# A change to a kernel

A Trainium2 kernel in raw Bass for eight cores. Each change is traced through the code before it is run; then its result is given, and at the end why.

## The inputs

The reference program's inputs, by name, type and shape, before any split over the cores:

~~~text
x: float32 [8, 128, 256]
ctx_2048: float32 [8, 128, 256]
mask_BxS2_bk0: bool [8, 128]
L0_xattn_W_qkv: float32 [768, 256]
L0_xattn_W_o: float32 [256, 256]
L0_xattn_beta_q: float32 []
L0_xattn_beta_k: float32 []
L0_xattn_gate: float32 []
L0_xattn_log_tau: float32 []
L0_ffn_gate_w: float32 [256, 8]
L0_ffn_w1: float32 [8, 256, 128]
L0_ffn_b1: float32 [8, 128]
L0_ffn_w2: float32 [8, 128, 256]
L0_ffn_b2: float32 [8, 256]
L0_ffn_shared_w1: float32 [256, 256]
L0_ffn_shared_b1: float32 [256]
L0_ffn_shared_w2: float32 [256, 256]
L0_ffn_shared_b2: float32 [256]
L1_xattn_Wq: float32 [256, 256]
L1_xattn_Wk: float32 [256, 256]
L1_xattn_Wv: float32 [256, 256]
L1_ffn_gate_w: float32 [8, 256]
L1_ffn_w1: float32 [8, 256, 176]
L1_ffn_w3: float32 [8, 256, 176]
L1_ffn_w2: float32 [8, 176, 256]
L1_ffn_sw1: float32 [256, 352]
L1_ffn_sw3: float32 [256, 352]
L1_ffn_sw2: float32 [352, 256]
L2_ffn_router_w: float32 [64, 256]
L2_ffn_gate_up_proj: float32 [64, 128, 256]
L2_ffn_down_proj: float32 [64, 256, 64]
L2_ffn_shared_gate_w: float32 [64, 256]
L2_ffn_shared_up_w: float32 [64, 256]
L2_ffn_shared_down_w: float32 [256, 64]
L2_ffn_shared_expert_gate_w: float32 [1, 256]
L3_xattn_Wh: float32 [2, 128, 128]
L3_xattn_wg_w: float32 [256, 256]
L3_xattn_wo_w: float32 [256, 256]
L3_xattn_gn_gamma: float32 [256]
L3_xattn_gn_beta: float32 [256]
L3_ffn_w_gate: float32 [256, 8]
L3_ffn_w_gate_up: float32 [8, 256, 256]
L3_ffn_w_down: float32 [8, 128, 256]
L3_ffn_w_sh_gate_up: float32 [256, 1024]
L3_ffn_w_sh_down: float32 [512, 256]
~~~

## The kernel

This version passes the check below. Parts that the changes do not touch are left out, as marked.

~~~python
from contextlib import ExitStack
import concourse.bass as bass
from concourse import mybir
F32 = mybir.dt.float32
F32R = mybir.dt.float32r
U8 = mybir.dt.uint8
ALU = mybir.AluOpType
ACT = mybir.ActivationFunctionType
AX = mybir.AxisListType
P = 128
D = 256
K = D // P
CORES = 8
B = 8
SQ = P // B
T = B * P
LN_EPS = 1e-5
RMS_EPS = 1e-6
GN_EPS = 1e-3
HEADS1 = 32
HD1 = D // HEADS1
G4 = 4 * HD1
GROUPS1 = D // G4
PAIR = 2 * SQ
STEP = 3 * SQ
HALF = HEADS1 // K
TASKS = [(0, 1, True), (1, 1, True), (2, 1, True), (4, 1, False), (3, 1, True), (5, 1, False), (6, 2, False)]
TASK_BANKS = [0, 1, 0, 4, 1, 0, 1]
SORT_TASKS, GAP_TASK, END_TASK = [0, 1, 2], 3, 4
TASKS_AFTER = [[5], [6]]
TURNS_AFTER = [[], [0], [1], [2], [3]]
SUMS_AFTER = {0: (0, 3), 2: (3, 6), 3: (6, 8)}
CLIP = 54
NEG = -3.0e38
class Ffn:
    def __init__(self, experts, unit, shared, gate_rows, top, up, act, widths, shared_last=False):
        self.experts, self.gate_rows, self.top, self.up, self.act = experts, gate_rows, top, up, act
        rows = [(unit, e) for e in range(experts)]
        rows = rows + [(shared, experts)] if shared_last else [(shared, None)] + rows
        edges = [sum(u for u, _ in rows[:i]) for i in range(len(rows) + 1)]
        self.groups, at = [], 0
        for width in widths:
            cut = [(max(a, at), min(b, at + width), e) for a, b, (_, e) in zip(edges, edges[1:], rows)]
            self.groups.append(Group(up, at, width, [(a - at, b - a, e) for a, b, e in cut if b > a]))
            at += width
        assert at == edges[-1]
class Group:
    def __init__(self, up, first, width, segments):
        self.up, self.first, self.width, self.segments = up, first, width, segments
        self.chunks = [(a, min(P, width - a)) for a in range(0, width, P)]
        self.down_at = up * K * width
        self.down_cols = len(self.chunks) * D
        self.cols = self.down_at + self.down_cols
FFN = [
    Ffn(8, 128, 256, 8, 2, 1, ACT.Gelu, [256, 512, 384, 128]),
    Ffn(8, 176, 352, 8, 2, 2, ACT.Silu, [352, 512, 512, 256, 128]),
    Ffn(64, 64, 64, 65, 8, 2, ACT.Silu, [512] * 7 + [384, 192], shared_last=True),
    Ffn(8, 128, 512, 8, 2, 2, ACT.Silu, [512, 512, 384, 128]),
]
GROUPS = [g for f in FFN for g in f.groups]
BASE = [sum(len(f.groups) for f in FFN[:n]) for n in range(len(FFN) + 1)]
MAXW = 512
UPW = max(g.down_at for g in GROUPS)
DOWNW = max(g.down_cols for g in GROUPS)
SPLIT0 = BASE[1]
POOL_SPLIT = [BASE[1], BASE[1] + 1]
UP_SLOTS, DOWN_SLOTS = 3, 4
HIGH_SLOTS = 3
WARM_START = 6
WARM_SUM = [0, 5, 3]
WARM_TURN = [0, 0, 5, 2, 0, 2, 3, 5]
WARM_TURNED = 1
WARM_QUERIES, WARM_WEIGHTS, WARM_GROUP_NORM = 1, 3, 8
WH_AT = 3 * K * D
WHT_AT = WH_AT + K * P
GATE_AT = []
_at = WHT_AT + K * P
for _f in FFN:
    GATE_AT.append(_at)
    _at += K * _f.gate_rows
REST_W = _at
F0_HIDDEN = sum(g.width for g in FFN[0].groups)
EARLY = 2 * K * D + 2 * K * D + F0_HIDDEN + 5 * B * HEADS1
SPLIT_BLOCKS = [2 * n + 1 for n in range(1, len(FFN))]
def program(nc, x_in, ident_in, coef_in, attn0_in, ctx_t, ctx_n, kv_in, rest_in, mask_in, b1_in, b2_in,
            gamma_in, beta_in, decay_in, headmask_in, w_in, out):
    with ExitStack() as ctx:
        def sb(name, shape, dt=F32):
            return ctx.enter_context(nc.sbuf_tensor(name, shape, dt))
        def sem(name):
            return ctx.enter_context(nc.semaphore(name))
        x = sb("x", [P, D])
        xn = sb("xn", [P, D])
        xt = sb("xt", [P, K, P])
        stat, mv = sb("stat", [P, 6]), sb("mv", [P, 2])
        var_eps, rstd, mhalf = sb("var_eps", [P, 1]), sb("rstd", [P, 1]), sb("mhalf", [P, 1])
# ... lines 97 to 99 left out
        def sb_early(name, shape):
            return early.enter_context(nc.sbuf_tensor(name, shape, F32))
# ... lines 102 to 107 left out
        with nc.sbuf_tensor("kf", [P, B, D], F32) as kf:
            pass
        wup_l1 = sb("wup_l1", [P, UPW], F32R)
        with nc.sbuf_tensor("kt", [P, K, T], F32) as kt:
# ... lines 112 to 115 left out
        ct = sb("ct", [P, K, T])
        cn = sb("cn", [P, B, D])
        rest_w = sb("rest_w", [P, REST_W])
# ... lines 119 to 134 left out
        with nc.sbuf_tensor("ksq", [P, B, D], F32) as ksq:
            pass
        v3 = sb("v3", [P, B, D])
# ... lines 138 to 142 left out
        with nc.sbuf_tensor("avn", [P, D], F32) as avn:
# ... lines 144 to 146 left out
        e1 = phase1.enter_context(nc.sbuf_tensor("e1", [P, 4, 512], F32))
        qx = phase1.enter_context(nc.sbuf_tensor("qx", [P, K, B // 2, HALF, 2 * SQ], F32))
# ... lines 149 to 151 left out
        wr, wgam, wbet, yn = sb("wr", [P, D]), sb("wgam", [P, D]), sb("wbet", [P, D]), sb("yn", [P, D])
# ... lines 153 to 157 left out
        ps = ctx.enter_context(nc.psum_tensor("ps", [P, 8, 512], F32))
# ... lines 159 to 175 left out
        v3_ps, v3_ready, diag_zero = sem("v3_ps"), sem("v3_ready"), sem("diag_zero")
# ... lines 177 to 183 left out
        vals_ps, sk_ready, mixed_out = sem("vals_ps"), sem("sk_ready"), [sem("mixed_out0"), sem("mixed_out1")]
# ... lines 185 to 193 left out
        wg_ps, wr_ready, wgb_ready, a_ps, a_ready, at_ps, ad_ready, o3_ps = (sem(n) for n in (
            "wg_ps", "wr_ready", "wgb_ready", "a_ps", "a_ready", "at_ps", "ad_ready", "o3_ps"))
        gn_ready, gnr_ready, y3_ready, y3t_ps = (sem(n) for n in ("gn_ready", "gnr_ready", "y3_ready", "y3t_ps"))
        y3t_ready = [sem("y3t_ready0"), sem("y3t_ready1")]
        def rest(n, k):
            return rest_w[:, (n * K + k) * D:(n * K + k + 1) * D]
        def router(n, k):
            a = GATE_AT[n] + k * FFN[n].gate_rows
            return rest_w[:, a:a + FFN[n].gate_rows]
        def up_parts(g):
            n = GROUPS[g].down_at
            return n // 2, n
        def lows(g):
            return len([i for i in range(SPLIT0, g + 1) if i not in POOL_SPLIT])
        def pool_lows(g):
            return len([i for i in range(SPLIT0, g + 1) if i in POOL_SPLIT])
        def row_spans(group):
            full = sum(P for _, size in group.chunks if size == P)
            spans = [(group.width - full, slice(full, full + P))] if full < group.width else []
            return spans + ([(P, slice(0, full))] if full else [])
        def xt_count(block):
            return block + 1 if block < 4 else block
        def keys(b):
            return slice(b * P, (b + 1) * P)
        def batches(j):
            b, n, _ = TASKS[j]
            return slice(b, b + n)
        def tasks_for(first, end):
            return max(j for j, (b, n, _) in enumerate(TASKS) if b < end and b + n > first) + 1
        def with_values(j):
            return len([t for t in TASKS[:j + 1] if t[2]])
        def own(windows):
            if len(windows.shape) == 3:
                return windows.rearrange("p k (b t) -> p k b t", t=STEP)[:, :, :, 0:SQ]
            return windows.rearrange("p (b t) -> p b t", t=STEP)[:, :, 0:SQ]
        def window(b):
            a = b * STEP - b % 2 * SQ
            return slice(a, a + PAIR)
        def pair(b):
            return slice(b // 2 * PAIR, (b // 2 + 1) * PAIR)
        UNITS = [(c, w) for c in range(K) for w in range(B // 2)]
        def mixed(c, r):
            return (rr[:, c, r, :, :].rearrange("p h (b t) -> p h b t", t=SQ),
                    ps[:, 4 + 2 * c + r, :].rearrange("p (b h t) -> p h b t", b=B, h=4))
        def unit_parts(u):
            return [slice(0, 1), slice(1, 2)] if u + 1 == len(UNITS) else [slice(0, 2)]
        def score_banks(u):
            return 2 * (u % 2)
        GATE_BANK, UP_BANK, HT_BANK, Y_BANK, X_BANK = 0, 2, 4, 6, 7
        Q_BANKS, AV_BANKS, Z_BANKS = [2, 5], [5, 3], [0, 3]
        TOKEN_BANKS = [UP_BANK, X_BANK]
        HEAD_BANKS, TURN_BANKS = [2, 5], [5, 1]
        block_ = ctx.enter_context(nc.Block())
        @block_.sync
        def _(sp):
# ... lines 249 to 252 left out
            for k in range(K):
                sp.dma_start(ct[:, k, :], ctx_t[k * P:(k + 1) * P, :]).then_inc(ld_ct[k], 16)
            for k in range(K):
                sp.dma_start(kv_w[:, k, :], kv_in[:, k * 2 * D:(k + 1) * 2 * D]).then_inc(ld_kv[k], 16)
            sp.dma_start(cn[:, :, :], ctx_n.rearrange("b p d -> p b d")).then_inc(ld_cn, 16)
            sp.dma_start(attn0_w[:, 1, :, :].rearrange("p k d -> p (k d)"), attn0_in[:, K * D:2 * K * D]).then_inc(ld_wo, 16)
            sp.dma_start(rest_w[:, :], rest_in).then_inc(ld_rest, 16)
            def load_up(g):
                n, last = GROUPS[g].down_at, g - UP_SLOTS
                if 0 <= last < SPLIT0:
                    sp.wait_ge(up_ps, last + 1)
                elif last in POOL_SPLIT:
                    sp.wait_ge(wup_rest, pool_lows(last))
                elif last >= SPLIT0:
                    sp.wait_ge(wup_lo, lows(last))
                sp.dma_start(up_ring[:, g % UP_SLOTS, 0:n], w_in[g][:, 0:n]).then_inc(up_loaded[g % UP_SLOTS], 16)
            def load_down(g):
                a, n, last = GROUPS[g].down_at, GROUPS[g].down_cols, g - DOWN_SLOTS
                if last >= 0:
                    sp.wait_ge(dn_ps, last + 1)
                sp.dma_start(down_ring[:, g % DOWN_SLOTS, 0:n], w_in[g][:, a:a + n]).then_inc(down_loaded[g % DOWN_SLOTS], 16)
# ... lines 274 to 296 left out
        SMALL = 16 * 7
        @block_.gpsimd
        def _(pool):
# ... lines 300 to 302 left out
            pool.memset(qd[:, :, :], 0.0).then_inc(diag_zero, 1)
            def power(block):
                pool.wait_ge(mv_ready, block + 1)
                pool.tensor_tensor(rstd[:, :], var_eps[:, :], mhalf[:, :], ALU.pow).then_inc(rstd_ready, 1)
            def key_squares(j):
                pool.wait_ge(kf_ready, j + 1)
                pool.tensor_tensor(ksq[:, batches(j), :], kf[:, batches(j), :], kf[:, batches(j), :], ALU.mult).then_inc(ksq_ready, 1)
# ... lines 310 to 317 left out
            def low_up(g):
                half, n = up_parts(g)
                for p, c in enumerate((slice(0, half), slice(half, n))):
                    pool.wait_ge(wup_hi, 2 * (g - SPLIT0) + 1 + p)
                    last = pool.tensor_tensor(wup_l[g % 2][:, c], up_ring[:, g % UP_SLOTS, c], wup_h[g % HIGH_SLOTS][:, c].bitcast(F32),
                                              ALU.subtract)
                last.then_inc(wup_rest, 1)
# ... lines 325 to 329 left out
            for block in (3, 4, 5, 6):
                power(block)
            pool.wait_ge(wr_ready, 1)
            pool.wait_ge(ld_small, SMALL)
            pool.tensor_tensor(wgam[:, :], wr[:, :], gam[:, :], ALU.mult).then_inc(wgb_ready, 1)
            pool.tensor_tensor(wbet[:, :], wr[:, :], bet[:, :], ALU.mult).then_inc(wgb_ready, 1)
            pool.wait_ge(gn_ready, 1)
            pool.tensor_tensor(rstd[:, :], var_eps[:, :], mhalf[:, :], ALU.pow).then_inc(gnr_ready, 1)
            power(7)
        @block_.tensor
        def _(pe):
            def stay_busy(steps, bank=X_BANK):
                for _ in range(steps):
                    pe.matmul(ps[:, bank, 0:P], spare[:, :], spare[:, :], start=True, stop=True)
            def turn(block):
                stay_busy(WARM_TURN[block], bank=UP_BANK + 1 if block == 2 else X_BANK)
                for k in range(K):
                    half = xn[:, k * P:(k + 1) * P]
                    pe.wait_ge(xn_ready, 2 * block + k + 1)
                    pe.transpose(ps[:, TOKEN_BANKS[k], 0:P], half, ident[:, :]).then_inc(xt_ps[k], 1)
                    if block in SPLIT_BLOCKS:
                        last = pe.transpose(ps[:, HT_BANK, k * P:(k + 1) * P], half, ident[:, :])
                if block in SPLIT_BLOCKS:
                    last.then_inc(xth_ps, 1)
                stay_busy(WARM_TURNED, bank=UP_BANK + 1)
            def tokens(block, k):
                pe.wait_ge(xt_ready[k], xt_count(block))
                return xt[:, k, :]
            def project(dst, w, source):
                for k in range(K):
                    last = pe.matmul(dst, source(k), w(k), start=k == 0, stop=k == K - 1)
                return last
            def own_products(dst, weights, moving, steps, ready=()):
                for k in range(steps):
                    if k:
                        for signal in ready:
                            pe.wait_ge(*signal)
                    for i in range(2):
                        for b in range(i, B, 2):
                            last = pe.matmul(dst(pair(b)), weights(k, window(b)), moving(k, b),
                                             start=i == 0 and k == 0, stop=i == 1 and k == steps - 1)
                return last
            def own_keys(bank, ready=()):
                return own_products(lambda rows: ps[rows, bank, 0:P], lambda k, c: qd[:, k, c],
                                    lambda k, b: ct[:, k, keys(b)], K, ready)
            def own_context(bank):
                return own_products(lambda rows: ps[rows, bank, 0:D], lambda _, c: ed[:, c], lambda _, b: cn[:, b, :], 1)
            def residual(block):
                if block:
                    pe.wait_ge(x_added, block)
                else:
                    pe.wait_ge(ld_x, 16)
                pe.matmul(ps[:, Y_BANK, 0:D], ident[:, :], x[:, :], start=True, stop=False)
# ... lines 383 to 396 left out
            def key_turns(w):
                pe.wait_ge(kf_ready, tasks_for(2 * w, 2 * w + 2))
                if w == 0:
                    pe.wait_ge(gt_ready, 1)
                else:
                    pe.wait_ge(kt_ready, w)
                for k in range(K):
                    for t in range(2):
                        last = pe.transpose(ps[:, X_BANK, (2 * k + t) * P:(2 * k + t + 1) * P],
                                            kf[:, 2 * w + t, k * P:(k + 1) * P], ident[:, :])
                last.then_inc(kt_ps, 1)
# ... lines 408 to 440 left out
            def up(g):
                group, slot = GROUPS[g], g % UP_SLOTS
                if g >= 2:
                    pe.wait_ge(h_ready, g - 1)
                if g < SPLIT0:
                    pe.wait_ge(up_loaded[slot], 16 * (g // UP_SLOTS + 1))
                    project(ps[:, UP_BANK + g % 2, 0:group.width],
                            lambda k: up_ring[:, slot, k * group.width:(k + 1) * group.width], lambda k: xt[:, k, :]).then_inc(up_ps, 1)
                    return
                i = g - SPLIT0
                pe.wait_ge(wup_hi, 2 * i + 2)
                if g in POOL_SPLIT:
                    pe.wait_ge(wup_rest, pool_lows(g))
                else:
                    pe.wait_ge(wup_lo, lows(g))
                high, low = wup_h[g % HIGH_SLOTS], wup_l[g % 2]
                parts = [(k, xt_h, half) for k in range(K) for half in (high, low)] + [(k, xt_l, high) for k in range(K)]
                for m in range(2):
                    dst = ps[:, (GATE_BANK, UP_BANK)[m] + g % 2, 0:group.width]
                    for p, (k, src, half) in enumerate(parts):
                        if g in BASE and m == 0 and src is xt_l:
                            pe.wait_ge(xl_ready, BASE.index(g))
                        a = (m * K + k) * group.width
                        last = pe.matmul(dst, src[:, k, :], half[:, a:a + group.width], start=p == 0, stop=p == len(parts) - 1)
                last.then_inc(up_ps, 1)
            def hidden_turn(g):
                pe.wait_ge(h_ready, g + 1)
                if g >= 2:
                    pe.wait_ge(ht_ready, g - 1)
                for a, size in GROUPS[g].chunks:
                    last = pe.transpose(ps[0:size, HT_BANK + g % 2, a:a + P], hid[:, g % 2, a:a + size], ident[:, :])
                last.then_inc(ht_ps, 1)
            def down(g, first, last_group):
                group, slot = GROUPS[g], g % DOWN_SLOTS
                pe.wait_ge(ht_ready, g + 1)
                pe.wait_ge(down_loaded[slot], 16 * (g // DOWN_SLOTS + 1))
                for c, (a, size) in enumerate(group.chunks):
                    last = pe.matmul(ps[:, Y_BANK, 0:D], ht[0:size, g % 2, a:a + P], down_ring[0:size, slot, c * D:(c + 1) * D],
                                     start=first and c == 0, stop=last_group and c == len(group.chunks) - 1)
                last.then_inc(dn_ps, 1)
            def experts(n):
                f, count, g0 = FFN[n], len(FFN[n].groups), BASE[n]
                if n == 2:
                    pe.wait_ge(v3_ready, 2)
                if n < 3:
                    stay_busy(WARM_SUM[n], bank=GATE_BANK)
                    residual(2 * n + 1)
                if n == 2:
                    pe.wait_ge(v3_ready, 4)
                turn(2 * n + 1)
                if n == 0:
                    pe.wait_ge(ld_rest, 16)
                project(ps[:, HT_BANK + 1, 0:f.gate_rows], lambda k: router(n, k), lambda k: tokens(2 * n + 1, k)).then_inc(lg_ps, 1)
                if n:
                    pe.wait_ge(xh_ready, n)
                for i in range(count + 2):
                    if i < count:
                        up(g0 + i)
                    if 1 <= i <= count:
                        hidden_turn(g0 + i - 1)
                    if n == 0 and i < len(TASKS_AFTER):
                        for j in TASKS_AFTER[i]:
                            keys_values(j)
                    if n == 0 and i == 0:
                        pe.wait_ge(gate_ready, 1)
                        pe.transpose(ps[0:f.experts + 1, X_BANK, 0:P], gates[:, 0:f.experts + 1], ident[:, :]).then_inc(gt_ps, 1)
                    if n == 0 and i == 1:
                        pe.wait_ge(ld_small, SMALL)
                        pe.wait_ge(gt_ready, 1)
                        pe.matmul(ps[:, Y_BANK, 0:D], gt[:, :], b2[:, :], start=False, stop=False)
                    if n == 0 and i < len(TURNS_AFTER):
                        for w in TURNS_AFTER[i]:
                            key_turns(w)
                    if i >= 2:
                        down(g0 + i - 2, n == 3 and i == 2, i == count + 1)
            def attend1():
                pe.wait_ge(kt_ready, B // 2)
                turn(2)
                project(ps[:, 2, 0:D], lambda k: rest(0, k), lambda k: tokens(2, k)).then_inc(q1_ps, 1)
                def values(b):
                    last = project(ps[:, 4 + (b - B // 2) // 2, b % 2 * D:(b % 2 + 1) * D], lambda k: kv_w[:, k, D:2 * D],
                                   lambda k: ct[:, k, keys(b)])
                    if b % 2:
                        last.then_inc(vals_ps, 1)
                for b in range(B // 2, B - 1):
                    values(b)
                stay_busy(WARM_QUERIES)
                pe.wait_ge(qn_ready, 1)
                for k in range(K):
                    last = pe.transpose(ps[:, Y_BANK, k * P:(k + 1) * P], qn[:, k * P:(k + 1) * P], ident[:, :])
                last.then_inc(qnt_ps, 1)
                values(B - 1)
                def scores(u):
                    c, w = UNITS[u]
                    pe.wait_ge(kt_ready, w + 1)
                    pe.wait_ge(qx_ready, u + 1)
                    if u >= 2:
                        pe.wait_ge(sk_ready, u - 1)
                    for t in range(2):
                        last = pe.matmul(ps[:, score_banks(u) + t, 0:HALF * SQ], kt[:, c, keys(2 * w + t)],
                                         qx[:, c, w, :, t * SQ:(t + 1) * SQ], start=True, stop=True)
                    last.then_inc(s1_ps, 1)
                def mix(u):
                    c, w = UNITS[u]
                    if u == 0:
                        pe.wait_ge(vo_ready, B // 2 + 2)
                    if u == len(UNITS) // 2:
                        pe.wait_ge(qx_ready, len(UNITS))
                    for t in range(2):
                        b = 2 * w + t
                        if t < len(unit_parts(u)):
                            pe.wait_ge(e1_ready, u + t + 1)
                        for r in range(2):
                            for s in range(2):
                                a = t * HALF * SQ + (2 * r + s) * 4 * SQ
                                last = pe.matmul(ps[2 * G4 * s:2 * G4 * (s + 1), 4 + 2 * c + r, b * 4 * SQ:(b + 1) * 4 * SQ],
                                                 vo[:, b, 4 * c + 2 * r + s, :], e1[:, u % 4, a:a + 4 * SQ],
                                                 start=True, stop=True)
                    last.then_inc(o1_ps, 1)
                def output_turn(c):
                    for r in range(2):
                        pe.wait_ge(mixed_out[r], c + 1)
                    for h in range(4):
                        for r in range(2):
                            last = pe.transpose(ps[:, 4 + 2 * c + h // 2, (h % 2 * 2 + r) * P:(h % 2 * 2 + r + 1) * P], rr[:, c, r, h, :],
                                                ident[:, :])
                    last.then_inc(rrt_ps, 1)
                for u in range(len(UNITS) + 2):
                    if u < len(UNITS):
                        scores(u)
                    if u >= 2:
                        mix(u - 2)
                output_turn(0)
                output_turn(1)
            def values3(b):
                for h in range(2):
                    at_ = (b % 2) * D + h * P
                    last = pe.matmul(ps[:, b // 2, at_:at_ + P], ct[:, h, keys(b)],
                                     rest_w[:, WH_AT + h * P:WH_AT + (h + 1) * P], start=True, stop=True)
                if b % 2:
                    last.then_inc(v3_ps, 1)
            def attend2():
                for b in range(4):
                    values3(b)
                turn(4)
                pe.wait_ge(qd_ready[0], 2)
                own_keys(4, ready=[(qd_ready[1], 2)]).then_inc(sc_ps, 1)
                for b in range(4, B):
                    values3(b)
                pe.wait_ge(ex_ready, 2)
                pe.transpose(ps[:, 5, 0:P], ex[:, :], ident[:, :]).then_inc(ept_ps, 1)
                stay_busy(WARM_WEIGHTS)
                pe.wait_ge(ed_ready, 2)
                own_context(Y_BANK).then_inc(y_ps, 1)
            def retain():
                for h in range(2):
                    wt = rest_w[:, WHT_AT + h * P:WHT_AT + (h + 1) * P]
                    last = pe.matmul(ps[:, 5, h * P:(h + 1) * P], wt, wt, start=True, stop=True)
                last.then_inc(g3_ps, 1)
                turn(6)
                pe.wait_ge(g3_ready, 1)
                for h in range(2):
                    pe.matmul(ps[:, Z_BANKS[h], 0:P], g3[:, h, :], tokens(6, h), start=True, stop=True).then_inc(z3_ps[h], 1)
                residual(6)
                for h in range(2):
                    pe.wait_ge(qd_ready[h], 3)
                    own_products(lambda rows: ps[rows, HEAD_BANKS[h], 0:P], lambda _, c: qd[:, h, c],
                                 lambda _, b: ct[:, h, keys(b)], 1).then_inc(a_ps, 1)
                for h in range(2):
                    pe.wait_ge(a_ready, h + 1)
                    last = pe.matmul(ps[:, 3, h * SQ:(h + 1) * SQ], a_own[:, h * P:(h + 1) * P], headmask[:, HALF:HALF + SQ],
                                     start=True, stop=True)
                last.then_inc(at_ps, 1)
                project(ps[:, 1, 0:D], lambda k: rest(1, k), lambda k: xt[:, k, :]).then_inc(wg_ps, 1)
                pe.wait_ge(ad_ready, 1)
                pe.wait_ge(v3_ready, 4)
                for h in range(2):
                    cols = slice(h * P, (h + 1) * P)
                    last = own_products(lambda rows: ps[rows, 4, cols], lambda _, c: qd[:, h, c], lambda _, b: v3[:, b, cols], 1)
                last.then_inc(o3_ps, 1)
                stay_busy(WARM_GROUP_NORM)
                for k in range(K):
                    pe.wait_ge(y3_ready, k + 1)
                    pe.transpose(ps[:, TURN_BANKS[k], 0:P], yn[:, k * P:(k + 1) * P], ident[:, :]).then_inc(y3t_ps, 1)
                for k in range(K):
                    pe.wait_ge(y3t_ready[k], 1)
                    last = pe.matmul(ps[:, Y_BANK, 0:D], qt[:, k, :], rest(2, k), start=False, stop=k == K - 1)
                last.then_inc(y_ps, 1)
            attend0()
# ... lines 630 to 637 left out
        def _(act):
            def copy(dst, src):
                return act.activation(dst, src, ACT.Copy)
            def keys_values(j):
                b, n, values = TASKS[j]
                act.wait_ge(kv_ps, j + 1)
                copy(kf[:, batches(j), :].rearrange("p b d -> p (b d)"), ps[:, TASK_BANKS[j], 0:n * D]).then_inc(kf_ready, 1)
                if j == 0:
                    act.wait_ge(const_ready, 3)
                if values:
                    copy(vo[:, b, :, 0:G4], ps[:, TASK_BANKS[j], D:2 * D].rearrange("p (g e) -> p g e", e=G4)).then_inc(vo_ready, 1)
            def key_copy(w):
                act.wait_ge(kt_ps, w + 1)
                copy(kt[:, :, 2 * w * P:2 * (w + 1) * P],
                     ps[:, X_BANK, :].rearrange("p (k t) -> p k t", k=K)).then_inc(kt_ready, 1)
            def mixed_copy(c, r):
                act.wait_ge(o1_ps, 4 * c + 4)
                copy(*mixed(c, r)).then_inc(mixed_out[r], 1)
            def x_copy(block):
                act.wait_ge(xn_ready, 2 * (block + 1))
                copy(x[:, :], ps[:, Y_BANK, 0:D]).then_inc(x_added, 1)
            def table(function):
                act.activation(unused[:, :], rms_eps[:, :], function)
            def weights_out(n):
                act.wait_ge(ept_ps, n)
                if n == 1:
                    act.wait_ge(diag_zero, 2)
                copy(own(ed[:, :]), ps[:, 5, 0:P].rearrange("p (b t) -> p b t", t=SQ)).then_inc(ed_ready, 1)
            def high_up(g):
                half, n = up_parts(g)
                act.wait_ge(up_loaded[g % UP_SLOTS], 16 * (g // UP_SLOTS + 1))
                if g - HIGH_SLOTS >= SPLIT0:
                    act.wait_ge(up_ps, g - HIGH_SLOTS + 1)
                for c in (slice(0, half), slice(half, n)):
                    copy(wup_h[g % HIGH_SLOTS][:, c], up_ring[:, g % UP_SLOTS, c]).then_inc(wup_hi, 1)
            def experts(n):
                f, count, g0 = FFN[n], len(FFN[n].groups), BASE[n]
                if n:
                    act.wait_ge(xth_ps, n)
                    copy(xt_h[:, :, :].rearrange("p k t -> p (k t)"), ps[:, HT_BANK, 0:D]).then_inc(xh_ready, 1)
                if n == 3:
                    x_copy(7)
                act.wait_ge(nlm_ready, n + 1)
                if f.top == 2:
                    act.activation(le[:, 0:f.experts], lg[:, 0:f.experts], ACT.Tanh, bias=nlm[:, :]).then_inc(le_ready, 1)
                else:
                    act.activation(le[:, f.experts:f.gate_rows], lg[:, f.experts:f.gate_rows], ACT.Exp, scale=-1.0)
                    act.activation(le[:, 0:f.experts], lg[:, 0:f.experts], ACT.Exp, bias=nlm[:, :]).then_inc(le_ready, 1)
                    table(f.act)
                for i in range(count + 1):
                    if i < count:
                        g = g0 + i
                        w = GROUPS[g].width
                        if g >= 2:
                            act.wait_ge(h_ready, g - 1)
                        if n == 0:
                            act.wait_ge(z_ready, g + 1)
                            src = zb[:, g % 2, 0:w]
                        else:
                            act.wait_ge(up_ps, g + 1)
                            src = ps[:, GATE_BANK + g % 2, 0:w]
                        scale = rstd[:, :] if n else 1.0
                        act.activation(s_act[:, g % 2, 0:w], src, f.act, scale=scale).then_inc(s_ready, 1)
                    if n == 0 and i < len(TASKS_AFTER):
                        for j in TASKS_AFTER[i]:
                            keys_values(j)
                    if n == 0 and i == 0:
                        act.wait_ge(gt_ps, 1)
                        copy(gt[:, :], ps[0:f.experts + 1, X_BANK, 0:P]).then_inc(gt_ready, 1)
                    if n == 0 and i == count:
                        act.wait_ge(kss_ready, len(SUMS_AFTER))
                        act.activation(k_a[:, :], kss[:, :], ACT.Sqrt, bias=rms_eps[:, :], scale=1.0 / HD1).then_inc(key_roots, 1)
                    if n == 0 and i < len(TURNS_AFTER):
                        for w in TURNS_AFTER[i]:
                            key_copy(w)
                    if i >= 1 and (n or i < count):
                        g = g0 + i - 1
                        group = GROUPS[g]
                        act.wait_ge(ht_ps, g + 1)
                        if g >= 2:
                            act.wait_ge(dn_ps, g - 1)
                        for rows, c in row_spans(group):
                            last = copy(ht[0:rows, g % 2, c], ps[0:rows, HT_BANK + g % 2, c])
                        last.then_inc(ht_ready, 1)
                    if n and i < count - 1 and g0 + i + 3 < len(GROUPS):
                        high_up(g0 + i + 3)
                if n and g0 + count + 2 < len(GROUPS):
                    high_up(g0 + count + 2)
            def first_groups(n):
                high_up(BASE[n])
                high_up(BASE[n] + 1)
# ... lines 729 to 739 left out
            act.wait_ge(avt_ps, 1)
            copy(avt[:, 0, :], ps[:, AV_BANKS[0], 0:P]).then_inc(av_ready[0], 1)
            x_copy(1)
            keys_values(GAP_TASK)
            keys_values(END_TASK)
            experts(0)
            def values(i):
                b = B // 2 + 2 * i
                act.wait_ge(vals_ps, i + 1)
                copy(vo[:, b:b + 2, :, 0:G4].rearrange("p b g e -> p (b g) e"),
                     ps[:, 4 + i, :].rearrange("p (g e) -> p g e", e=G4)).then_inc(vo_ready, 1)
            first_groups(1)
            x_copy(2)
            act.wait_ge(q1_ps, 1)
            act.wait_ge(rstd_ready, 3)
            act.activation(qsq[:, :], ps[:, 2, 0:D], ACT.Square, scale=rstd[:, :]).then_inc(qsq_ready, 1)
            act.wait_ge(qss_ready, 1)
            act.activation(q_r[:, :], qss[:, :], ACT.Sqrt, bias=rms_eps[:, :], scale=1.0 / HD1).then_inc(qrs_ready, 1)
            values(0)
            table(ACT.Exp)
            values(1)
            for u in range(len(UNITS)):
                for i, b in enumerate(unit_parts(u)):
                    c = slice(b.start * HALF * SQ, b.stop * HALF * SQ)
                    act.wait_ge(sk_ready, u + i + 1)
                    act.activation(e1[:, u % 4, c], e1[:, u % 4, c], ACT.Exp, scale=HD1 ** -0.5).then_inc(e1_ready, 1)
                if u == len(UNITS) - 2:
                    mixed_copy(0, 0)
            table(ACT.Silu)
            mixed_copy(1, 0)
            high_up(BASE[1] + 2)
            experts(1)
            def values3(w):
                act.wait_ge(v3_ps, w + 1)
                copy(v3[:, 2 * w:2 * w + 2, :], ps[:, w, :].rearrange("p (b d) -> p b d", b=2)).then_inc(v3_ready, 1)
            x_copy(4)
            values3(0)
            values3(1)
            table(ACT.Exp)
            act.wait_ge(negm_ready, 2)
            act.activation(ex[:, :], sc[:, :], ACT.Exp, bias=negm[:, :], accum_out=esum[:, :]).then_inc(ex_ready, 1)
            weights_out(2)
            values3(2)
            values3(3)
            experts(2)
            act.wait_ge(g3_ps, 1)
            copy(g3[:, :, :].rearrange("p h d -> p (h d)"), ps[:, 5, 0:D]).then_inc(g3_ready, 1)
            x_copy(6)
            act.wait_ge(rstd_ready, 7)
            for h in range(2):
                act.wait_ge(a_ps, h + 1)
                act.activation(a_own[:, h * P:(h + 1) * P], ps[:, HEAD_BANKS[h], 0:P], ACT.Copy, scale=rstd[:, :]).then_inc(a_ready, 1)
            act.wait_ge(wg_ps, 1)
            act.activation(wr[:, :], ps[:, 1, 0:D], ACT.Relu, scale=rstd[:, :]).then_inc(wr_ready, 1)
            act.wait_ge(y3t_ps, 1)
            copy(qt[:, 0, :], ps[:, TURN_BANKS[0], 0:P]).then_inc(y3t_ready[0], 1)
            experts(3)
        @block_.vector
        def _(dve):
            steps = [0]
            def step(instruction):
                instruction.then_inc(dve_step, 1)
                steps[0] += 1
                return steps[0]
            def after(instruction):
                dve.wait_ge(dve_step, step(instruction))
            def moments(src):
                after(dve.bn_stats(stat[:, :], src))
                after(dve.bn_aggr(mv[:, :], stat[:, :]))
            def norm(block):
                done = {1: (y_ps, 1), 2: (dn_ps, BASE[1]), 4: (dn_ps, BASE[2]), 6: (dn_ps, BASE[3]), 7: (y_ps, 3)}
                src = x[:, :]
                if block in done:
                    dve.wait_ge(*done[block])
                    src = ps[:, Y_BANK, 0:D]
                elif block:
                    dve.wait_ge(x_added, block)
                moments(src)
                for k in range(K):
# ... lines 819 to 821 left out
            def diagonal(banks, done, count):
                for k in range(K):
                    dve.wait_ge(done[k], count)
                    dve.tensor_copy(own(qd[:, k, :]), ps[:, banks[k], 0:P].rearrange("p (b t) -> p b t", t=SQ)).then_inc(
                        qd_ready[k], 1)
            def turned(block):
                for k in range(K):
                    dve.wait_ge(xt_ps[k], block + 1)
                    dve.tensor_copy(xt[:, k, :], ps[:, TOKEN_BANKS[k], 0:P]).then_inc(xt_ready[k], 1)
            def key_squares(first, end):
                dve.wait_ge(ksq_ready, tasks_for(first, end))
                dve.tensor_reduce(kss[:, first * HEADS1:end * HEADS1], ksq[:, first:end, :].rearrange("p b (n d) -> p (b n) d", d=HD1),
                                  AX.X, ALU.add).then_inc(kss_ready, 1)
            def reciprocal_roots(half):
                c = slice(half * B * HEADS1 // 2, (half + 1) * B * HEADS1 // 2)
                step(dve.reciprocal(k_y[:, c], k_a[:, c]))
# ... lines 838 to 934 left out
            def low_up(g, parts=(0, 1)):
                half, n = up_parts(g)
                if g - 2 >= SPLIT0:
                    dve.wait_ge(up_ps, g - 1)
                for p in parts:
                    c = (slice(0, half), slice(half, n))[p]
                    dve.wait_ge(wup_hi, 2 * (g - SPLIT0) + 1 + p)
                    last = dve.tensor_tensor(wup_l[g % 2][:, c], up_ring[:, g % UP_SLOTS, c], wup_h[g % HIGH_SLOTS][:, c].bitcast(F32),
                                             ALU.subtract)
                if parts[-1] == 1:
                    last.then_inc(wup_lo, 1)
            def experts(n):
                count, g0 = len(FFN[n].groups), BASE[n]
                norm(2 * n + 1)
                turned(2 * n + 1)
                if n:
                    dve.wait_ge(xh_ready, n)
                    for k in range(K):
                        dve.wait_ge(xt_ready[k], xt_count(2 * n + 1))
                    dve.tensor_tensor(xt_l[:, :, :].rearrange("p k t -> p (k t)"), xt[:, :, :].rearrange("p k t -> p (k t)"),
                                      xt_h[:, :, :].rearrange("p k t -> p (k t)").bitcast(F32), ALU.subtract).then_inc(xl_ready, 1)
                route(n)
                if n == 0:
                    dve.wait_ge(ld_small, SMALL)
                    at_ = 0
                    for i in range(count + 1):
                        if i:
                            hidden(n, g0 + i - 1)
                        if i < count:
                            g, w = g0 + i, GROUPS[g0 + i].width
                            dve.wait_ge(up_ps, g + 1)
                            if g >= 2:
                                dve.wait_ge(s_ready, g - 1)
                            dve.scalar_tensor_tensor(zb[:, g % 2, 0:w], ps[:, UP_BANK + g % 2, 0:w], rstd[:, :], b1[:, at_:at_ + w],
                                                     ALU.mult, ALU.add).then_inc(z_ready, 1)
                            at_ += w
                        if i in SUMS_AFTER:
                            key_squares(*SUMS_AFTER[i])
                    dve.wait_ge(kss_ready, len(SUMS_AFTER))
                    step(dve.tensor_scalar(k_h[:, :], kss[:, :], -0.5 / HD1, -0.5 * RMS_EPS, ALU.mult, ALU.add))
                    g = g0 + count - 1
                    dve.wait_ge(ht_ps, g + 1)
                    dve.wait_ge(dn_ps, g - 1)
                    dve.wait_ge(ht_ready, g)
                    for rows, c in row_spans(GROUPS[g]):
                        last = dve.tensor_copy(ht[0:rows, g % 2, c], ps[0:rows, HT_BANK + g % 2, c])
                    last.then_inc(ht_ready, 1)
                    dve.wait_ge(key_roots, 1)
                    reciprocal_roots(0)
                else:
                    for i in range(count):
                        hidden(n, g0 + i)
                        if i + 2 < count:
                            low_up(g0 + i + 2)
                        elif g0 + count < len(GROUPS):
                            low_up(g0 + count, parts=[i + 2 - count])
                if n == 3:
                    dve.wait_ge(dn_ps, g0 + count)
                    dve.wait_ge(x_added, 7)
                    dve.tensor_tensor(x[:, :], ps[:, Y_BANK, 0:D], x[:, :], ALU.add).then_inc(x_added, 1)
            def attend1():
# ... lines 996 to 1016 left out
                def queries(u):
                    c, w = UNITS[u]
                    a = c * P + 2 * w * SQ
                    dve.tensor_tensor(qx[:, c, w, :, :], ps[:, Y_BANK, a:a + 2 * SQ].unsqueeze(1).broadcast_to([P, HALF, 2 * SQ]),
                                      headmask[:, 0:HALF].unsqueeze(2).broadcast_to([P, HALF, 2 * SQ]), ALU.mult).then_inc(qx_ready, 1)
                def scaled(u):
                    c, w = UNITS[u]
                    dve.wait_ge(dve_step, normed)
                    dve.wait_ge(s1_ps, u + 1)
                    if u >= 4:
                        dve.wait_ge(o1_ps, u - 3)
                    norms = k_y[:, 2 * w * HEADS1:2 * (w + 1) * HEADS1].rearrange("p (b n) -> p b n", b=2)[:, :, c * HALF:(c + 1) * HALF]
                    dst = e1[:, u % 4, :].rearrange("p (b n t) -> p b n t", b=2, t=SQ)
                    src = ps[:, score_banks(u):score_banks(u) + 2, 0:2 * P].rearrange("p b (n t) -> p b n t", t=SQ)
                    for b in unit_parts(u):
                        dve.tensor_tensor(dst[:, b], src[:, b], norms[:, b].unsqueeze(3).broadcast_to([P, b.stop - b.start, HALF, SQ]),
                                          ALU.mult).then_inc(sk_ready, 1)
                def mixed_copy(c, r):
                    dve.wait_ge(o1_ps, 4 * c + 4)
                    dve.tensor_copy(*mixed(c, r)).then_inc(mixed_out[r], 1)
# ... lines 1037 to 1049 left out
                    def heads(s):
                        parts = ps[:, 4 + 2 * c:6 + 2 * c, :].rearrange("p m n -> p (m n)")[:, s * G4:]
                        return bass.AP(tensor=parts.tensor, offset=parts.offset,
                                       ap=[list(parts.ap[0]), [2 * G4, 4], [4 * 2 * G4 + HD1, 4], [1, HD1]])
# ... lines 1054 to 1063 left out
            def attend2():
                after(dve.tensor_copy(maskf[:, :], masku[:, :]))
                step(dve.tensor_scalar(maskb[:, :], maskf[:, :], -1.0, 1e30, ALU.add, ALU.mult))
                after(dve.tensor_reduce(valid[:, :], maskf[:, :], AX.X, ALU.max))
                norm(4)
                diagonal(TOKEN_BANKS, xt_ps, 5)
                low_up(BASE[2] + 1, parts=[0])
                dve.wait_ge(rstd_ready, 5)
                after(dve.tensor_scalar(rstd_s[:, :], rstd[:, :], D ** -0.5, None, ALU.mult))
                dve.wait_ge(sc_ps, 2)
                after(dve.scalar_tensor_tensor(ps[:, 4, P:2 * P], ps[:, 4, 0:P], rstd_s[:, :], maskf[:, :], ALU.mult, ALU.mult))
                after(dve.tensor_tensor(sc[:, :], ps[:, 4, P:2 * P], maskb[:, :], ALU.add))
                dve.tensor_reduce(negm[:, :], sc[:, :], AX.X, ALU.max, negate=True).then_inc(negm_ready, 1)
                low_up(BASE[2] + 1, parts=[1])
                dve.wait_ge(ex_ready, 2)
                after(dve.reciprocal(rsum[:, :], esum[:, :]))
                after(dve.tensor_scalar(rsum[:, :], rsum[:, :], valid[:, :], None, ALU.mult))
                dve.wait_ge(y_ps, 2)
                dve.wait_ge(x_added, 4)
                dve.scalar_tensor_tensor(x[:, :], ps[:, Y_BANK, 0:D], rsum[:, :], x[:, :], ALU.mult, ALU.add).then_inc(x_added, 1)
            def retain():
# ... lines 1085 to 1100 left out
                for k in range(K):
                    c = slice(k * P, (k + 1) * P)
                    dve.scalar_tensor_tensor(yn[:, c], yn[:, c], rstd[:, :], wbet[:, c], ALU.mult, ALU.add).then_inc(y3_ready, 1)
                dve.wait_ge(y3t_ps, 2)
                dve.tensor_copy(qt[:, 1, :], ps[:, TURN_BANKS[1], 0:P]).then_inc(y3t_ready[1], 1)
# ... lines 1106 to 1115 left out
def halves(m):
    import numpy as np
    return np.concatenate([m[k * P:(k + 1) * P] for k in range(K)], axis=1)
def pack(firsts, second):
    import numpy as np
    width = second.shape[0]
    rows = -(-width // P) * P
    second = np.concatenate([second, np.zeros((rows - width, D), np.float32)], axis=0)
    return np.concatenate([halves(m) for m in firsts] + [second[r:r + P] for r in range(0, rows, P)], axis=1)
def decay_table():
    import numpy as np
    gam = 1.0 - 2.0 ** (-5.0 - np.arange(2, dtype=np.float64))
    s, t = np.arange(P)[:, None], np.arange(P)[None, :]
    d = np.where(t <= s, gam[:, None, None] ** (t - s), 0.0)
    d = d / np.sqrt(d.sum(axis=-1))[:, None, :] / np.sqrt(float(P))
    return np.ascontiguousarray(d.transpose(1, 0, 2).astype(np.float32))
def kernel(**inputs):
# ... lines 1133 to 1137 left out
    def units(w):
        return w.transpose(1, 0, 2).reshape(w.shape[1], -1)
# ... lines 1140 to 1144 left out
    rest = cat([halves(m) for m in (a["L1_xattn_Wq"].T, a["L3_xattn_wg_w"], a["L3_xattn_wo_w"])] +
               [wh[h] for h in range(2)] + [wh[h].T for h in range(2)] + [halves(g) for g in gates], axis=1)
# ... lines 1147 to 1182 left out
    ap = {k: nc.dram_tensor(k, v.shape, mybir.dt.from_np(v.dtype), kind="ExternalInput").ap() for k, v in maps[0].items()}
    ws = [ap.pop(f"w{n}_in") for n in range(len(w))]
    out = nc.dram_tensor("y_out", (P, D), F32, kind="ExternalOutput").ap()
# ... lines 1186 to 1189 left out
~~~

## The check

Each version is built for the chip and then run in the instruction-level simulator with its race detector on. The run must end, and the outputs must be finite and agree with the reference within bounds. A version can fail by a data race, a semaphore race, a deadlock, NaN or inf, wrong values, a read of memory that it has not written, or a refusal by the build. The simulator fills memory that was never written with NaN and refuses most reads of bytes that still belong to an earlier tile.

## Change 1, to the kernel above

~~~diff
--- before.py
+++ after.py
@@ -67,10 +67,10 @@
 UP_SLOTS, DOWN_SLOTS = 3, 4
 HIGH_SLOTS = 3
 WARM_START = 6
-WARM_SUM = [0, 5, 3]
-WARM_TURN = [0, 0, 5, 2, 0, 2, 3, 5]
+WARM_SUM = [0, 0, 3]
+WARM_TURN = [0, 0, 5, 0, 5, 2, 3, 5]
 WARM_TURNED = 1
-WARM_QUERIES, WARM_WEIGHTS, WARM_GROUP_NORM = 1, 3, 8
+WARM_QUERIES, WARM_SCORES, WARM_WEIGHTS, WARM_GROUP_NORM = 1, 8, 3, 8
 WH_AT = 3 * K * D
 WHT_AT = WH_AT + K * P
 GATE_AT = []
@@ -351,7 +351,7 @@
                         last = pe.transpose(ps[:, HT_BANK, k * P:(k + 1) * P], half, ident[:, :])
                 if block in SPLIT_BLOCKS:
                     last.then_inc(xth_ps, 1)
-                stay_busy(WARM_TURNED, bank=UP_BANK + 1)
+                stay_busy(WARM_TURNED, bank=HT_BANK + 1 if block == 3 else UP_BANK + 1)
             def tokens(block, k):
                 pe.wait_ge(xt_ready[k], xt_count(block))
                 return xt[:, k, :]
@@ -480,13 +480,11 @@
                 last.then_inc(dn_ps, 1)
             def experts(n):
                 f, count, g0 = FFN[n], len(FFN[n].groups), BASE[n]
-                if n == 2:
-                    pe.wait_ge(v3_ready, 2)
                 if n < 3:
                     stay_busy(WARM_SUM[n], bank=GATE_BANK)
                     residual(2 * n + 1)
-                if n == 2:
-                    pe.wait_ge(v3_ready, 4)
+                if n == 1:
+                    pe.wait_ge(v3_ready, 2)
                 turn(2 * n + 1)
                 if n == 0:
                     pe.wait_ge(ld_rest, 16)
@@ -494,6 +492,8 @@
                 if n:
                     pe.wait_ge(xh_ready, n)
                 for i in range(count + 2):
+                    if n == 1 and i == 1:
+                        pe.wait_ge(v3_ready, 4)
                     if i < count:
                         up(g0 + i)
                     if 1 <= i <= count:
@@ -513,6 +513,13 @@
                             key_turns(w)
                     if i >= 2:
                         down(g0 + i - 2, n == 3 and i == 2, i == count + 1)
+            def values3(b):
+                for h in range(2):
+                    at_ = (b % 2) * D + h * P
+                    last = pe.matmul(ps[:, b // 2, at_:at_ + P], ct[:, h, keys(b)],
+                                     rest_w[:, WH_AT + h * P:WH_AT + (h + 1) * P], start=True, stop=True)
+                if b % 2:
+                    last.then_inc(v3_ps, 1)
             def attend1():
                 pe.wait_ge(kt_ready, B // 2)
                 turn(2)
@@ -570,23 +577,18 @@
                         scores(u)
                     if u >= 2:
                         mix(u - 2)
+                pe.wait_ge(sk_ready, len(UNITS) + 1)
+                for b in (0, 1, 4, 5):
+                    values3(b)
                 output_turn(0)
                 output_turn(1)
-            def values3(b):
-                for h in range(2):
-                    at_ = (b % 2) * D + h * P
-                    last = pe.matmul(ps[:, b // 2, at_:at_ + P], ct[:, h, keys(b)],
-                                     rest_w[:, WH_AT + h * P:WH_AT + (h + 1) * P], start=True, stop=True)
-                if b % 2:
-                    last.then_inc(v3_ps, 1)
+                for b in (2, 3, 6, 7):
+                    values3(b)
             def attend2():
-                for b in range(4):
-                    values3(b)
                 turn(4)
                 pe.wait_ge(qd_ready[0], 2)
                 own_keys(4, ready=[(qd_ready[1], 2)]).then_inc(sc_ps, 1)
-                for b in range(4, B):
-                    values3(b)
+                stay_busy(WARM_SCORES)
                 pe.wait_ge(ex_ready, 2)
                 pe.transpose(ps[:, 5, 0:P], ex[:, :], ident[:, :]).then_inc(ept_ps, 1)
                 stay_busy(WARM_WEIGHTS)
@@ -601,6 +603,7 @@
                 pe.wait_ge(g3_ready, 1)
                 for h in range(2):
                     pe.matmul(ps[:, Z_BANKS[h], 0:P], g3[:, h, :], tokens(6, h), start=True, stop=True).then_inc(z3_ps[h], 1)
+                project(ps[:, 1, 0:D], lambda k: rest(1, k), lambda k: xt[:, k, :]).then_inc(wg_ps, 1)
                 residual(6)
                 for h in range(2):
                     pe.wait_ge(qd_ready[h], 3)
@@ -611,7 +614,6 @@
                     last = pe.matmul(ps[:, 3, h * SQ:(h + 1) * SQ], a_own[:, h * P:(h + 1) * P], headmask[:, HALF:HALF + SQ],
                                      start=True, stop=True)
                 last.then_inc(at_ps, 1)
-                project(ps[:, 1, 0:D], lambda k: rest(1, k), lambda k: xt[:, k, :]).then_inc(wg_ps, 1)
                 pe.wait_ge(ad_ready, 1)
                 pe.wait_ge(v3_ready, 4)
                 for h in range(2):
@@ -670,11 +672,19 @@
                     act.wait_ge(up_ps, g - HIGH_SLOTS + 1)
                 for c in (slice(0, half), slice(half, n)):
                     copy(wup_h[g % HIGH_SLOTS][:, c], up_ring[:, g % UP_SLOTS, c]).then_inc(wup_hi, 1)
+            V3_ORDER = [0, 2, 1, 3]
+            def values3(i):
+                w = V3_ORDER[i]
+                act.wait_ge(v3_ps, i + 1)
+                copy(v3[:, 2 * w:2 * w + 2, :], ps[:, w, :].rearrange("p (b d) -> p b d", b=2)).then_inc(v3_ready, 1)
             def experts(n):
                 f, count, g0 = FFN[n], len(FFN[n].groups), BASE[n]
                 if n:
                     act.wait_ge(xth_ps, n)
                     copy(xt_h[:, :, :].rearrange("p k t -> p (k t)"), ps[:, HT_BANK, 0:D]).then_inc(xh_ready, 1)
+                if n == 1:
+                    values3(2)
+                    values3(3)
                 if n == 3:
                     x_copy(7)
                 act.wait_ge(nlm_ready, n + 1)
@@ -765,32 +775,27 @@
                     act.activation(e1[:, u % 4, c], e1[:, u % 4, c], ACT.Exp, scale=HD1 ** -0.5).then_inc(e1_ready, 1)
                 if u == len(UNITS) - 2:
                     mixed_copy(0, 0)
+            mixed_copy(1, 0)
+            values3(0)
+            values3(1)
             table(ACT.Silu)
-            mixed_copy(1, 0)
             high_up(BASE[1] + 2)
             experts(1)
-            def values3(w):
-                act.wait_ge(v3_ps, w + 1)
-                copy(v3[:, 2 * w:2 * w + 2, :], ps[:, w, :].rearrange("p (b d) -> p b d", b=2)).then_inc(v3_ready, 1)
             x_copy(4)
-            values3(0)
-            values3(1)
             table(ACT.Exp)
             act.wait_ge(negm_ready, 2)
             act.activation(ex[:, :], sc[:, :], ACT.Exp, bias=negm[:, :], accum_out=esum[:, :]).then_inc(ex_ready, 1)
             weights_out(2)
-            values3(2)
-            values3(3)
             experts(2)
             act.wait_ge(g3_ps, 1)
             copy(g3[:, :, :].rearrange("p h d -> p (h d)"), ps[:, 5, 0:D]).then_inc(g3_ready, 1)
             x_copy(6)
             act.wait_ge(rstd_ready, 7)
+            act.wait_ge(wg_ps, 1)
+            act.activation(wr[:, :], ps[:, 1, 0:D], ACT.Relu, scale=rstd[:, :]).then_inc(wr_ready, 1)
             for h in range(2):
                 act.wait_ge(a_ps, h + 1)
                 act.activation(a_own[:, h * P:(h + 1) * P], ps[:, HEAD_BANKS[h], 0:P], ACT.Copy, scale=rstd[:, :]).then_inc(a_ready, 1)
-            act.wait_ge(wg_ps, 1)
-            act.activation(wr[:, :], ps[:, 1, 0:D], ACT.Relu, scale=rstd[:, :]).then_inc(wr_ready, 1)
             act.wait_ge(y3t_ps, 1)
             copy(qt[:, 0, :], ps[:, TURN_BANKS[0], 0:P]).then_inc(y3t_ready[0], 1)
             experts(3)
~~~

### Trace

1. The diff, hunk by hunk.
 - Constants: `WARM_SUM[1]` 5 to 0; `WARM_TURN[3]` 2 to 0; `WARM_TURN[4]` 0 to 5; new `WARM_SCORES` = 8.
 - `turn`: for block 3 the last filler matmul goes to bank 5 instead of bank 3.
 - PE `experts`: the two v3_ready waits of n == 2 go; n == 1 gains `v3_ready >= 2` before `turn(3)` and `>= 4` at i == 1.
 - PE `values3` moves out of `attend2` into the end of `attend1`, in order (0,1,4,5), both output turns, (2,3,6,7), after `sk_ready >= 9`. Banks 0, 2, 1, 3.
 - `attend2`: filler `WARM_SCORES` in bank 7.
 - `retain`: the wg project into bank 1 moves before `residual(6)`.
 - Scalar engine: `values3` with `V3_ORDER`, copies 0 and 1 after `mixed_copy(1, 0)`, copies 2 and 3 inside `experts(1)`; the wr activation moves before the a_own pair; `table(ACT.Silu)` moves.

2. Are banks 0 to 3 free when `values3` starts? `score_banks(u)` gives 0,1 for even u and 2,3 for odd u. There are 8 units. DVE's `scaled` increments sk_ready once for units 0 to 6 and twice for unit 7 (`unit_parts`), so the total is 9. The wait is `len(UNITS) + 1` = 9, so every score read is complete. It cannot block newly: `mix(7)` already waits `e1_ready` 8 and 9, each of which follows sk_ready 9. Closed.

3. Do indices agree across engines? PE increments v3_ps after b = 1 (bank 0), 5 (bank 2), 3 (bank 1), 7 (bank 3), as 1, 2, 3, 4. Scalar i = 0..3 takes w = 0, 2, 1, 3, waits `i + 1`, reads bank w, and writes `v3[:, 2w:2w+2]`. Bank w holds b = 2w and 2w+1 at columns 0 and 256. Middle trip: i = 1, w = 2, v3_ps >= 2, bank 2, batches 4 and 5. They agree. Each matmul has start and stop set on disjoint columns; the Trainium skill's PSUM page says start clears bits over the bank and not data, so nothing already written is lost.

4. Are the operands there? `ct` was read by `values(b)` in `attend1`, and is still read in `retain`, so it is live. `rest_w` is waited for in `experts(0)` by `ld_rest`. v3 is declared just after `with nc.sbuf_tensor("ksq"...)` closes, so it can occupy ksq's bytes, and v3 is now written earlier. The last ksq read is DVE's `key_squares(6, 8)`, third increment of kss_ready. The Scalar engine waits `kss_ready >= 3` in `experts(0)`, before any v3 copy. Pool's ksq writes precede those reads through ksq_ready. The overlay holds.

5. Could the tail of `attend1` deadlock? Scalar: `mixed_copy(1,0)` needs o1_ps 8, from PE's mixes. `values3(0)` needs v3_ps 1, issued before `output_turn(0)`. `output_turn(1)` needs mixed_out[0] at 2, which Scalar gives before its v3 waits. PE then does batches 2,3,6,7 with no wait. `residual(3)` waits x_added 3 from DVE, whose tail is partly left out but relies on rrt_ps, already sent. `v3_ready >= 2` is met by copies that need only earlier PE work. `turn(3)` then gives xth_ps; Scalar copies xt_h and runs copies 2 and 3, needing v3_ps 3 and 4, already issued. PE's wait for 4 at i == 1 comes after `xh_ready`. No cycle.

6. What overwrites the four banks before they are read?
 - `stay_busy(0)` writes nothing in bank 0.
 - `turn(3)` writes bank 2, behind v3_ready 2, which is the bank 2 copy; bank 0 is read by then too.
 - The block 3 filler is in bank 5, not bank 3, which is still pending.
 - `up(4)` writes banks 0 and 2: v3_ready 2 covers the copies, and xt's read of bank 2 is covered by `tokens(3, k)`.
 - `up(5)` writes banks 1 and 3, after v3_ready 4.

 Every printed overwrite has its wait.

7. Is bank 5 free for the block 3 filler? `output_turn(0)` filled banks 4 and 5 and DVE's `heads` reads them. The filler follows transposes that wait for xn_ready 7 and 8, and block 3's `norm` reads x, after x_added 3, a value computed from those reads. The logits project writes bank 5 next, on the same engine; matmuls start and complete in program order. Bank 4's transposes close by the same chain.

8. Is bank 7 free for the five fillers before `turn(4)`? Its last printed use is `turn(3)` with k = 1, read by DVE in `turned(3)`; `tokens(3, 1)` waited for xt_ready[1]. The gates transposes into X_BANK belong to n == 0. For the eight `WARM_SCORES` fillers, bank 7 holds block 4's k = 1 half, read by `diagonal` on DVE; `own_keys` waits `qd_ready[1] >= 2` before its k = 1 products. Later, `turn(5)` rewrites the bank on the same engine. `spare` is the same operand the other fillers use.

9. Which orders went with the removed waits of n == 2? `stay_busy(3, bank=0)`: bank 0 last held `up(8)`, read by the Scalar silu, and PE passed `h_ready >= 9` in `hidden_turn(8)`. Bank 3 after `turn(4)` last held `up(7)`, covered by h_ready 8. `turn(5)` rewrites bank 2, whose reader `diagonal` is covered by qd_ready[0] at 2. Bank 4, with DVE's score scratch, is covered by x_added 5 in `residual(5)`. Y_BANK: `own_context` waits ed_ready 2, which follows `x_copy(4)` on Scalar. `retain` keeps `v3_ready >= 4` before reading v3.

10. The wg move. Its xt operands: `tokens(6, 0)` and `tokens(6, 1)` come just before in the Z matmuls. Bank 1 last held `up(17)`, read before h_ready 18, which `hidden_turn(17)` waited for. Scalar reads bank 1 after wg_ps; the next writer is the k = 1 transpose into `TURN_BANKS[1]` = 1, waiting y3_ready 2, whose DVE writer uses `wbet`, made from wr. Scalar waits wg_ps before a_ps, and PE issues them in that order. `x_copy(6)` does not depend on wg. No cycle.

11. Does an earlier wr_ready let Pool overwrite rstd while a_own still uses it? Pool next waits `gn_ready` before its pow. Part of DVE's `retain` is left out, so the position of gn_ready is not visible; the printed a_ready, at_ps, ad_ready, o3_ps chain puts the group norm input after both a_own activations. wr itself still waits for rstd_ready 7, as before. wgam and wbet are written earlier, from gam and bet that `ld_small` covers.

12. Legality: activations read PSUM and write SBUF fp32; a `[128, 512]` bank is one full bank. No new tensor is allocated, and every new name is defined before its call, `V3_ORDER` and `values3` ahead of Scalar's `experts`.

13. Weighing: no fault was found in the printed lines. The riskiest access is `up(5)` overwriting banks 1 and 3 while v3 copies are pending, closed by `pe.wait_ge(v3_ready, 4)` at i == 1. What remains open is any PSUM scratch of DVE in the left-out parts of `attend1`, `route` and `hidden`. The forecast is that the version passes.

Verdict before the run: it passes the check (chance of passing: 86 in 100).

### Result

The version passed the check. It also gave the right result on a Trainium2 chip.

## Why change 1 passed

A near version failed with a data race:

~~~text
PsumBankConflict: PSUM bank conflict (core 0): PE WRITE(ps) and the earlier Activation READ(ps) both use PSUM bank 0, partitions 0-31, and nothing orders them: the earlier instruction is Activation instruction #54 and engine PE is only synchronized with Activation instructions through #53.
Prior Instruction I-1314 : ACT Activation wait:S[v3_ps]>=1 out=[dt.float32@v3_set:[[2048, 128], [1, 512]]] in=[dt.float32@ps_set:[[4096, 128], [1, 512]], 0, 1, 0] func=ActivationFunctionType.Copy  update:S[v3_ready]++1
[cut]
~~~

From that version to this one:

~~~diff
--- before.py
+++ after.py
@@ -68,5 +68,5 @@
 HIGH_SLOTS = 3
 WARM_START = 6
-WARM_SUM = [0, 1, 3]
+WARM_SUM = [0, 0, 3]
 WARM_TURN = [0, 0, 5, 0, 5, 2, 3, 5]
 WARM_TURNED = 1
@@ -352,5 +352,5 @@
                 if block in SPLIT_BLOCKS:
                     last.then_inc(xth_ps, 1)
-                stay_busy(WARM_TURNED, bank=UP_BANK + 1)
+                stay_busy(WARM_TURNED, bank=HT_BANK + 1 if block == 3 else UP_BANK + 1)
             def tokens(block, k):
                 pe.wait_ge(xt_ready[k], xt_count(block))
@@ -484,4 +484,6 @@
                     stay_busy(WARM_SUM[n], bank=GATE_BANK)
                     residual(2 * n + 1)
+                if n == 1:
+                    pe.wait_ge(v3_ready, 2)
                 turn(2 * n + 1)
                 if n == 0:
@@ -491,6 +493,6 @@
                     pe.wait_ge(xh_ready, n)
                 for i in range(count + 2):
-                    if n == 1 and i < 2:
-                        pe.wait_ge(v3_ready, 2 * i + 2)
+                    if n == 1 and i == 1:
+                        pe.wait_ge(v3_ready, 4)
                     if i < count:
                         up(g0 + i)
~~~

Moving the eight `values3` products to the end of `attend1` parks results in banks 0 to 3 while the Scalar engine still has to copy them out. PE must not write one of those banks before its copy finishes.

The near version shows the tightest place. With `WARM_SUM` of 1 for n == 1, `stay_busy(WARM_SUM[n], bank=GATE_BANK)` writes bank 0 before any wait on `v3_ready`. The message names the Activation waiting `S[v3_ps]>=1`, which is `values3(0)` reading bank 0, and a PE write to that bank ordered only through Activation #53. The PE instruction is not printed. In the printed lines it can only be the filler: nothing else on PE writes bank 0 between `values3(1)` and that version's `v3_ready` wait at i == 0, and `up(4)` came after that wait.

This version issues no filler there. It also puts `pe.wait_ge(v3_ready, 2)` before `turn(3)`, which writes bank 2, sends the block 3 filler to bank 5 instead of 3, and, as the near version already did, waits for 4 before `up(5)` writes banks 1 and 3. The near version also left `turn(3)`'s write of bank 2 and its filler's write of bank 3 with no wait on the copies; the message shown names only bank 0, so no result is shown for those two.

The rule is on the Trainium skill's PSUM page: two engines on one bank and quadrant at once collide, so they must be ordered by bank. The message applies it.

The trace in hindsight. The forecast was right. Step 6 decided it: it notes that `stay_busy(0)` writes nothing in bank 0, and finds the waits for bank 2 and for banks 1 and 3 and the move of the filler to bank 5. Step 13 names `up(5)` as riskiest, while the near run broke earlier, at bank 0.

One detail of step 2 is false: of the two counts that `mix(7)` waits for, `e1_ready` 8 follows `sk_ready` 8, and only `e1_ready` 9 follows `sk_ready` 9. `mix(7)` waits for 9 too, so the step's conclusion stands. Steps 5, 7 and 11 rest partly on left-out DVE lines of `attend1` and `retain`, which step 7 does not say. The pass settles for the simulator the doubt about unseen PSUM scratch; the separate chip run gave the right result.

To carry over. When PSUM results are produced earlier and evacuated later, list every PE write to those banks in between, warm-up fillers included, and find for each the wait on the evacuating copy.
